# A change to a kernel

A Trainium2 kernel in raw Bass. Each change is traced through the code before it is run; then its result is given, and at the end why.

## The kernel

This version passes the check below. Parts that the changes do not touch are left out, as marked.

~~~python
from contextlib import ExitStack
import numpy as np
import concourse.bass as bass
from concourse import mybir
F32 = mybir.dt.float32
BF16 = mybir.dt.bfloat16
F32R = mybir.dt.float32r
ALU = mybir.AluOpType
ACT = mybir.ActivationFunctionType
AX = mybir.AxisListType
B, SQ, D, SK = 16, 56, 256, 1500
PAIRS = B // 2
SLOT = 64
TOKENS = B * SQ
# ... lines 15 to 17 left out
THIRD = SK // 3
HEADS = 16
ROUND = 12582912.0
# ... lines 21 to 35 left out
    inv = 1.0 / np.float32(10000.0) ** (np.arange(0, 128, 2, dtype=np.float32) / np.float32(128))
# ... lines 37 to 41 left out
class Tally:
    def __init__(self):
        self.n = 0
    def __call__(self):
        self.n += 1
        return self.n
class Stage:
    def __init__(self, nc, ctx, name, sems, kept="", side=None):
        self.nc, self.ctx, self.name, self.side = nc, ctx, name, side
# ... lines 51 to 55 left out
    def sb(self, name, shape, dt=F32):
        return self.ctx.enter_context(self.nc.sbuf_tensor(f"{self.name}_{name}", shape, dt, side=self.side))
    def ps(self, name, shape, dt=F32):
        return self.ctx.enter_context(self.nc.psum_tensor(f"{self.name}_{name}", shape, dt))
# ... lines 60 to 62 left out
        for n, after in zip(nums, nums[1:] + [None]):
# ... lines 64 to 69 left out
    def __init__(self, nc, ctx, name, weights, side=None):
        self.ctx = ctx
        self.st = Stage(nc, ctx, name, "weights_in", side=side)
# ... lines 73 to 95 left out
def every_row(source):
    return source.unsqueeze(0).to_broadcast([128, source.shape[0]])
# ... lines 98 to 115 left out
def spread(col, shape):
    return col.unsqueeze(2).to_broadcast([col.shape[0], col.shape[1], shape])
# ... lines 118 to 123 left out
    def __init__(self, st, i=""):
# ... lines 125 to 135 left out
    v.tensor_scalar(ln.var[:, :], ln.mv[:, 1:2], 1e-5, None, ALU.add).then_inc(s["var_ready"], 1)
# ... lines 137 to 140 left out
def layernorm_vector(v, s, step, ln, x_tile, n=0):
# ... lines 142 to 145 left out
    g.tensor_tensor(ln.rstd[:, :], ln.var[:, :], minus_half[:, 0:1], ALU.pow).then_inc(s["rstd_ready"], 1)
def transpose_pair(pe, out_bank, src, ident):
    pe.transpose(out_bank[:, 0:128], src[:, 0:128], ident)
    return pe.transpose(out_bank[:, 128:256], src[:, 128:256], ident)
def quantise_vector(v, s, step, src, scratch, q, scale, inv):
    v.tensor_reduce(scale, src, AX.X, ALU.max, apply_absolute_value=True).then_inc(s["v"], 1)
    v.wait_ge(s["v"], step())
    v.tensor_scalar(scale, scale, 1.0 / 127.0, 1e-8, ALU.mult, ALU.max).then_inc(s["v"], 1)
    v.wait_ge(s["v"], step())
    v.reciprocal(inv, scale).then_inc(s["v"], 1)
    v.wait_ge(s["v"], step())
    v.tensor_scalar(scratch, src, inv, ROUND, ALU.mult, ALU.add).then_inc(s["v"], 1)
    v.wait_ge(s["v"], step())
    v.tensor_scalar(scratch, scratch, ROUND, 127.0, ALU.subtract, ALU.min).then_inc(s["v"], 1)
    v.wait_ge(s["v"], step())
    v.tensor_scalar(q, scratch, -127.0, None, ALU.max).then_inc(s["q_ready"], 1)
class Banks:
    def __init__(self, st, name, count):
        self.tiles = [st.ps(f"{name}{j}", [128, 512]) for j in range(count)]
        self.filled_sems = [st.sem[f"filled_{name}{j}"] for j in range(count)]
        self.copied_sems = [st.sem[f"copied_{name}{j}"] for j in range(count)]
        self.order = {}
# ... lines 168 to 232 left out
def head_attention(nc, core, kind, w, gate):
    RING = 32
    with ExitStack() as ctx:
        st = Stage(nc, ctx, f"xh{kind}",
                   "stored v here high_done low_done q_high q_low keys_high "
                   "var_ready rstd_ready xn_ready q_ready q_rows neg_max exp_done weighed oT_ready divided added "
                   "ctx_in parts_out values_in0 values_in1 mask_in0 mask_in1 "
                   + bank_sems("s", 4) + " " + bank_sems("t", 3) + " " + bank_sems("o", 1))
        s = st.sem
        sb, tb, ob = Banks(st, "s", 4), Banks(st, "t", 3), Banks(st, "o", 1)
# ... lines 243 to 245 left out
        ctxT = st.sb("ctxT", [128, 2, SK])
# ... lines 247 to 257 left out
        row = st.sb("row", [128, D])
        mask = [st.sb(f"mask{i}", [128, SK if kind == 2 else 2 * THIRD]) for i in range(2 if kind == 2 else 1)]
        if kind == 2:
            keys_high, keys_low = (st.sb(n, [128, 2, SK], F32R) for n in ("keys_high", "keys_low"))
            wkvT_high, wkvT_low = (st.sb(n, [128, 2, 2, D], F32R) for n in ("wkvT_high", "wkvT_low"))
            wqT, woT = st.sb("wqT", [128, 2, D], BF16), st.sb("woT", [128, 2, D], BF16)
# ... lines 264 to 270 stand in the diff
        plan = heads_plan(kind)
        for op, at in plan:
# ... lines 273 to 288 left out
            if op in ("Y", "Y2", "Y3"):
# ... lines 290 to 302 stand in the diff
                    n = 0
                    def load(dst, src):
                        nonlocal n
                        n += 1
                        sy.dma_start(dst, src).then_inc(b["load"], 16)
# ... lines 308 to 334 stand in the diff
                        v.tensor_copy(mask[0][:, 2 * THIRD - SQ:2 * THIRD], c[:, C_ADD0:C_ADD0 + SQ]).then_inc(b["padded"], 1)
# ... lines 336 to 370 stand in the diff
            @block.sync
            def _(sy):
                def context_here(b):
                    if b < B:
                        sy.wait_ge(s["ctx_in"], 16 * (b + 1))
                        sy.sem_inc(s["here"], 1)
# ... lines 377 to 403 left out
            def _(pe):
# ... lines 405 to 424 left out
                def make_values(b, low, high):
                    for i in range(low, high):
                        bank, filled = sb.take(pe, ("v", b, i))
                        for j in range(2):
                            n = 2 * i + j
                            at = slice(n * KC, (n + 1) * KC)
                            parts = [pair for k in range(2) for pair in split_parts(
# ... lines 432 to 519 left out
            def _(v):
# ... lines 521 to 584 left out
                for op, m in plan:
# ... lines 586 to 597 left out
                    elif op == "K":
                        b, h = m
                        for j in range(3):
# ... lines 601 to 603 left out
                            v.scalar_tensor_tensor(out=keys_low[:, h, cols], in0=bank[:, 0:THIRD], scalar=bk_col[:, h:h + 1],
                                                   in1=whole(keys_high[:, h, cols]), op0=ALU.add,
                                                   op1=ALU.subtract).then_inc(copied, 1)
                    elif op == "QB":
                        v.wait_ge(s["q_high"], 2 * m + 2)
                        source = ln.xnT[:, :, :].rearrange("p k (b q) -> p (k b) q", b=2)
                        for h in range(2):
                            high, low = (x[m % 2][:, :, :, h, :].rearrange("p k b q -> p (k b) q") for x in (queries_high, queries_low))
                            v.scalar_tensor_tensor(out=low, in0=source, scalar=c[:, C_PAIR + h:C_PAIR + h + 1], in1=whole(high),
# ... lines 613 to 619 stand in the diff
                            bank, copied = sb.get(v, ("v", m[0], i))
# ... lines 621 to 626 left out
                    elif op == "X":
# ... lines 628 to 648 left out
            def _(a):
                def copy_pair(key, dst, bf=False):
                    bank, copied = sb.get(a, key)
                    src = bank[:, 0:128].bitcast(BF16) if bf else bank[:, 0:D]
# ... lines 653 to 728 left out
        st = Stage(nc, ctx, "xq", "v made var_ready rstd_ready xn_ready w_high w_low squared summed norm_ready scaled "
                                  "q_high q_low stored0 stored1 ctx_in padded mask_in " + bank_sems("s", 4) + " " + bank_sems("t", 4), side="right")
        s = st.sem
        sb, tb = Banks(st, "s", 4), Banks(st, "t", 4)
# ... lines 733 to 740 left out
        wq, bq_all = early.tensors["wq"], early.tensors["bq_all"]
# ... lines 742 to 881 left out
                        a.activation(parts[name][0][:, :, :], early.tensors[name][:, :, :], ACT.Copy).then_inc(s["w_high"], 1)
# ... lines 883 to 913 left out
        to, last = (b + i // 4, 1 - i // 4), (b, i // 4)
# ... lines 915 to 928 left out
        parts = {name: [weights.sb(f"{name}_{part}", [128, 2, 512], F32R) for part in ("high", "low")] for name in ("wk", "wv")}
        ctx_high, ctx_low = (weights.sb(n, [128, 2, SK], F32R) for n in ("ctx_high", "ctx_low"))
        mask = weights.sb("mask", [128, SK])
# ... lines 932 to 934 left out
        st = Stage(nc, ctx, "xg",
                   "made q_in0 q_in1 parts_in0 parts_in1 parts_in2 squared summed norm_ready scaled keys_high "
                   "neg_max exp_done recip p_ready weighed "
                   + bank_sems("s", 4) + " " + bank_sems("t", 3) + " " + bank_sems("o", 1))
        s = st.sem
        sb, tb, ob = Banks(st, "s", 4), Banks(st, "t", 3), Banks(st, "o", 1)
# ... lines 941 to 953 left out
        wo, bk_all = kept.tensors["wo"], kept.tensors["bk_all"]
        bv_col, kn_w = core.column("x3_bv"), core.column("x3_kn")
        plan = grouped_plan()
        for op, at in plan:
# ... lines 958 to 1225 left out
    v.tensor_reduce(scale, src, AX.X, ALU.max, apply_absolute_value=True).then_inc(s["v"], 1)
# ... lines 1227 to 1237 left out
def ffn_int8(nc, core, w, gate):
    INNER, TILES = 704, 8
    WIDE, HALF = 2 * INNER, INNER // 2
    UPS, DOWNS = chunks_of(WIDE), chunks_of(INNER)
    NU, ND = len(UPS), len(DOWNS)
    with ExitStack() as ctx:
        st = Stage(nc, ctx, "f0", "load scaled stored v up_ints down_ints q_ready var_ready rstd_ready xn_ready "
                                  "silu_done hidden most_copied added " + bank_sems("s", 4) + " " + bank_sems("t", 2) + " " + bank_sems("y", 1),
                   kept="up_scales down_scales")
        s = st.sem
        sb, tb, yb = Banks(st, "s", 4), Banks(st, "t", 2), Banks(st, "y", 1)
# ... lines 1249 to 1252 left out
        w_scale, w_inv = st.sb("w_scale", [128, NU + 2]), st.sb("w_inv", [128, NU + 2])
        up_all, down_all = st.sb("up_all", [128, WIDE]), st.sb("down_all", [128, D])
        scale, inv = st.sb("scale", [128, 2 * TILES]), st.sb("inv", [128, 2 * TILES])
        work = st.sb("work", [128, INNER])
        hidden, y = st.sb("hidden", [128, INNER]), st.sb("y", [128, D])
# ... lines 1258 to 1264 left out
            def _(sy):
                sy.dma_start(ups[:, :, :], w["gate_up"].rearrange("(k p) n -> p k n", p=128)).then_inc(s["load"], 16)
                sy.dma_start(downs[:, :, :], w["down"].rearrange("(k p) n -> p k n", p=128)).then_inc(s["load"], 16)
                for i, (first, last, columns, dst, arrived) in enumerate(((0, NU, WIDE, up_all, "up_scales"), (NU, NU + 2, D, down_all, "down_scales"))):
                    cols = slice(128 * first, 128 * first + columns)
                    sy.wait_ge(s["scaled"], i + 1)
                    sy.dma_start(w["scales"][cols].rearrange("(k p) -> p k", p=128), w_scale[:, first:last],
                                 allow_slow_non_contiguous=True).then_inc(s["stored"], 16)
                    sy.wait_ge(s["stored"], 16 * (i + 1))
                    sy.dma_start(dst[:, :], w["scales"][cols].unsqueeze(0).to_broadcast([128, columns])).then_inc(s[arrived], 16)
            @block.vector
            def _(v):
                step = Tally()
                v.wait_ge(s["load"], 32)
                quantise_many(v, s, step, ups[:, :, :], ups_int[:, :, :], w_scale[:, 0:NU], w_inv[:, 0:NU], s["up_ints"])
                quantise_many(v, s, step, downs[:, :, :], downs_int[:, :, :], w_scale[:, NU:NU + 2], w_inv[:, NU:NU + 2],
                              s["down_ints"])
# ... lines 1282 to 1385 left out
                            v.tensor_tensor(hidden[:, :], silu[u % 2][:, :], b_part[u % 2][:, :], ALU.mult).then_inc(s["hidden"], 1)
# ... lines 1387 to 1425 left out
                def _(g):
                    for op, u in plan:
                        if op == "norm":
                            ln = lns[u % 2]
                            layernorm_pool(g, s, ln, core.minus_half, u)
                            g.wait_ge(s["rstd_ready"], u + 1)
# ... lines 1432 to 1439 left out
        u, at = m // tile, m % tile
# ... lines 1441 to 1448 left out
def linear_attention(nc, core, w, gate, ahead):
    HV = D + 1
    PAIR = NKC // 2
    with ExitStack() as ctx:
        st = Stage(nc, ctx, "x1", "load keys_load ones weights_high low_weights high_done low_done var_ready rstd_ready xn_ready exp_q exp_g "
                                  "q_feature g_ready v exp_k cut_k kv_done taken kv_cut gated ctx_in0 ctx_in1 rows_in0 rows_in1 "
                   + bank_sems("s", 3) + " " + bank_sems("o", 4) + " " + bank_sems("t", 1))
        s = st.sem
        sb, ob, tb = Banks(st, "s", 3), Banks(st, "o", 4), Banks(st, "t", 1)
# ... lines 1458 to 1460 left out
        ctxT = [st.sb(f"ctxT{b}", [128, 2, SK]) for b in range(2)]
        ctx_rows = [st.sb(f"ctx_rows{b}", [KC, NKC, HV]) for b in range(2)]
        wqT, wgT, woT = (st.sb(n, [128, 2, D]) for n in ("wqT", "wgT", "woT"))
        wkvT = st.sb("wkvT", [128, 2, 2 * D])
# ... lines 1465 to 1490 left out
        with nc.Block() as block:
# ... lines 1492 to 1597 left out
            def _(v):
# ... lines 1599 to 1635 left out
                def divide(b):
# ... lines 1637 to 1640 left out
                    view = bank[r, 0:272].rearrange("p (h n) -> p h n", h=2)
# ... lines 1642 to 1734 left out
            def _(g):
                for op, m in plan:
                    if op == "L":
                        layernorm_pool(g, s, ln, core.minus_half, m)
                    elif op == "P":
                        g.wait_ge(s["exp_k"], m + 1)
                        g.tensor_scalar(k_exp[m % 4][:, :], k_exp[m % 4][:, :], 1.0, None, ALU.min).then_inc(s["cut_k"], 1)
        st.reset()
# ... lines 1743 to 1760 stand in the diff
        relu, hidden = ([st.sb(f"{n}{i}", [128, HID]) for i in range(2)] for n in ("relu", "hidden"))
        hid_high, hid_low = ([st.sb(f"{n}{i}", [128, HID // 128, 128], F32R) for i in range(2)] for n in ("hid_high", "hid_low"))
        ms, rstd, gated = (st.sb(n, [128, TILES]) for n in ("ms", "h_rstd", "gated"))
# ... lines 1764 to 1814 stand in the diff
                        mm = pe.transpose(view[:, i * 128:(i + 1) * 128], proj[:, k * HID + i * 128:k * HID + (i + 1) * 128],
                                          core.ident_bf[:, :])
                    mm.then_inc(tb.filled_sems[k], 1)
            @block.scalar
            def _(a):
                for i in range(8):
                    j, n = i % 4, i // 4
                    a.wait_ge(sb.filled_sems[j], n + 1)
                    a.activation(fcT[:, :, i * 128:(i + 1) * 128],
                                 sb.tiles[j][:, 0:128].bitcast(BF16).rearrange("p (k n) -> p k n", k=2),
                                 ACT.Copy).then_inc(sb.copied_sems[j], 1)
                for k in range(2):
                    a.wait_ge(tb.filled_sems[k], 1)
                    a.activation(projT[:, :, k * 128:(k + 1) * 128],
                                 tb.tiles[k][:, :].bitcast(BF16).rearrange("p (i n) -> p i n", i=8),
                                 ACT.Copy).then_inc(tb.copied_sems[k], 1)
# ... lines 1831 to 1948 left out
                def _(g):
                    for op, u in plan:
                        if op == "norm":
                            layernorm_pool(g, s, lns[u % 2], core.minus_half, u)
                            g.wait_ge(s["rstd_ready"], u + 1)
                        elif op == "turn":
                            g.wait_ge(s["ms_ready"], u + 1)
                            g.tensor_tensor(rstd[:, u:u + 1], ms[:, u:u + 1], core.minus_half[:, 0:1], ALU.pow).then_inc(s["h_rstd"], 1)
                            g.wait_ge(s["h_rstd"], u + 1)
# ... lines 1958 to 1960 left out
        self.experts, self.k, self.bias, self.normalise = experts, k, bias, normalise
# ... lines 1962 to 1998 left out
def store_weights(sy, s, t, router, dram, before=0):
# ... lines 2000 to 2011 left out
        ahead = [("V", u + 1, 0)] + [("R", u + 1, i) for i in range(9)] if u + 1 < tiles else []
        behind = [("A", u - 1, i) for i in range(4)] if u else []
        late = {n: [(op, u - 1, 0)] for n, op in ((0, "H2"), (1, "H3"), (2, "H1"), (4, "H4"), (7, "H5"))} if u else {}
        early = dict(zip(range(5), [[op] for op in norm(u + 2)] + [[("PT", u + 2, 0)]])) if u + 2 < tiles else {}
# ... lines 2016 to 2021 left out
        ahead = ahead[some:]
# ... lines 2023 to 2030 left out
def transformer_front(nc, core, w, residual, tokT, ahead):
    NH, KV, HD, TILES = 32, 4, 128, 8
    GROUPS = 1 + NH // 4
    with ExitStack() as ctx:
        st = Stage(nc, ctx, "f1a", "made v normed var_ready rstd_ready xn_ready squared ms_ready h_rstd h_ready half_done "
                                   "cos_done swapped turned rope masked exp_done p_ready routed x2_ready tok_ready stored "
                   + bank_sems("s", 4) + " " + bank_sems("t", 3) + " " + bank_sems("a", 1))
        s = st.sem
        sb, tb, ab = Banks(st, "s", 4), Banks(st, "t", 3), Banks(st, "a", 1)
# ... lines 2040 to 2044 left out
        wq, wo, wk, wv, wr, bias_all = (ahead.tensors[k] for k in ("wq", "wo", "wk", "wv", "wr", "bias_all"))
# ... lines 2046 to 2065 left out
            def _(sy):
                ahead.begin(sy)
                ahead.wait(sy)
            @block.vector
            def _(v):
                for tile in probs:
                    v.memset(tile[:, :, :, :], 0.0).then_inc(s["made"], 1)
                v.memset(outT[:, :, :, :], 0.0).then_inc(s["made"], 1)
# ... lines 2074 to 2100 left out
                def _(sy):
                    for u in range(TILES):
                        tb.copied(sy, ("wT", u))
                        store_weights(sy, s, t * TILES + u, router, w["f1_weights"], u)
# ... lines 2105 to 2355 left out
def router_front(nc, core, w, tokT):
    TILES = 8
    with ExitStack() as ctx:
# ... lines 2359 to 2367 left out
            def _(sy):
                sy.dma_start(wr[:, :, :], w["f3_gateT"].rearrange("(k p) n -> p k n", p=128)).then_inc(s["load"], 16)
                sy.dma_start(bias_all[:, :], w["L3_ffn_expert_bias"].unsqueeze(0).to_broadcast([128, 8])).then_inc(s["load"], 16)
                sy.wait_ge(s["load"], 32)
# ... lines 2372 to 2376 left out
        with nc.Fori(0, PAIRS // TILES) as t:
            with nc.Block() as block:
                @block.sync
                def _(sy):
                    for u in range(TILES):
                        tb.copied(sy, ("route", u))
                        store_weights(sy, s, t * TILES + u, router, w["f3_weights"], u)
# ... lines 2384 to 2421 left out
                def _(a):
                    for op, u in plan:
# ... lines 2424 to 2435 left out
                        elif op == "route":
                            if u:
                                a.wait_ge(s["stored"], 16 * u)
                            a.activation(router.weightsT[:, :], bank[0:8, 0:128], ACT.Copy).then_inc(copied, 1)
                @block.gpsimd
                def _(g):
                    for op, u in plan:
                        if op == "norm":
# ... lines 2444 to 2454 stand in the diff
        sums = [[st.ps(f"sum{o}{h}", [128, 512]) for h in range(2)] for o in range(2)]
# ... lines 2456 to 2459 left out
        wgu_high, wgu_low = ([st.sb(f"{n}{i}", [128, 2, 2 * 128], F32R) for i in range(3)] for n in ("wgu_high", "wgu_low"))
        wd_high, wd_low = ([st.sb(f"{n}{i}", [128, D], F32R) for i in range(3)] for n in ("wd_high", "wd_low"))
        tok_high, tok_low = (st.sb(n, [128, 2, TOKENS], F32R) for n in ("tok_high", "tok_low"))
        a_part = [st.sb(f"a_part{i}", [128, HALF]) for i in range(2)]
        b_part = [st.sb(f"b_part{i}", [128, HALF]) for i in range(2)]
# ... lines 2465 to 2470 stand in the diff
            sb.number(("a", n), ("b", n))
        sb.number(*[("y", i) for i in range(PAIRS)])
        def arrived(eng, x):
# ... lines 2474 to 2483 stand in the diff
                        sy.wait_ge(s["wgu_low"], x - RING + 1)
                        sy.wait_ge(s["wd_low"], x - RING + 1)
                        sb.copied(sy, ("b", 2 * (x - RING) + 1))
                    sy.dma_start(wgu[i][:, :, :], wgu_dram[e].rearrange("(k p) n -> p k n", p=128)).then_inc(arrives, 16)
# ... lines 2488 to 2493 stand in the diff
                    x, h = jobs[n]
                    pe.wait_ge(s["wgu_low"], x + 1)
                    half = slice(h * HALF, (h + 1) * HALF)
                    for m, key in enumerate((("a", n), ("b", n))):
                        bank, filled = sb.take(pe, key)
                        cols = slice(m * 128, (m + 1) * 128)
                        pairs = [pair for k in range(2) for pair in split_parts(
                            wgu_high[x % 3][:, k, cols], wgu_low[x % 3][:, k, cols], tok_high[:, k, half], tok_low[:, k, half])]
# ... lines 2502 to 2538 left out
            def _(v):
                def wgu_parts(x):
                    v.wait_ge(s["wgu_high"], x + 1)
                    v.tensor_tensor(wgu_low[x % 3][:, :, :], wgu[x % RING][:, :, :], whole(wgu_high[x % 3][:, :, :]),
                                    ALU.subtract).then_inc(s["wgu_low"], 1)
                def wd_parts(x):
                    v.wait_ge(s["wd_high"], x + 1)
                    v.tensor_tensor(wd_low[x % 3][:, :], wd[x % RING][:, :], whole(wd_high[x % 3][:, :]), ALU.subtract).then_inc(s["wd_low"], 1)
# ... lines 2547 to 2552 stand in the diff
                    v.tensor_tensor(tok_low[:, k, :], token_columns(k), whole(tok_high[:, k, :]), ALU.subtract).then_inc(s["tok_low"], 1)
                wd_parts(0)
                v.memset(yT[:, :, :, :, :], 0.0).then_inc(s["padded"], 1)
                for n, (x, h) in enumerate(jobs):
                    part = slice(h * HALF, (h + 1) * HALF)
# ... lines 2558 to 2563 left out
                    if n >= 2:
                        v.wait_ge(s["act_ready"], n - 1)
                    if scale_gate and x:
                        bank, done = sb.get(v, ("a", n))
                        v.tensor_tensor(a_part[n % 2][:, :], bank[:, 0:HALF], weight[x % RING][:, part], ALU.mult).then_inc(done, 1)
                    bank, done = sb.get(v, ("b", n))
                    if x:
# ... lines 2571 to 2576 stand in the diff
                    v.scalar_tensor_tensor(out=core.x[:, i, :], in0=bank[:, 0:D], scalar=core.gates[:, gate:gate + 1],
                                           in1=core.x[:, i, :], op0=ALU.mult, op1=ALU.add).then_inc(done, 1)
            @block.scalar
            def _(a):
                def wgu_parts(x):
# ... lines 2582 to 2584 left out
                    a.activation(wgu_high[x % 3][:, :, :], wgu[x % RING][:, :, :], ACT.Copy).then_inc(s["wgu_high"], 1)
# ... lines 2586 to 2622 left out
            def _(g):
                for n, (x, h) in enumerate(jobs):
                    g.wait_ge(s["silu_done"], n + 1)
                    sb.copied(g, ("b", n))
                    if n >= 2:
# ... lines 2628 to 2639 stand in the diff
        router_front(nc, core, w, tokT)
        experts(nc, core, "f3b", gate, tokT, None, w["f3_w13T"], w["f3_w2T"], w["f3_weights"], 8, True)
COLUMNS = {"f1_ln1": ("L1_ffn_ln1_w", 2), "f1_ln2": ("L1_ffn_ln2_w", 2),
           "x2_bk": ("L2_xattn_bk", 2), "x2_bv": ("L2_xattn_bv", 2), "x3_bv": ("L3_xattn_bv", 4),
# ... lines 2644 to 2657 left out
def program(nc, A, out, scratch, stages):
    with ExitStack() as ctx:
# ... lines 2660 to 2665 stand in the diff
            s = st.sem
            with nc.Block() as block:
                @block.sync
                def _(sy):
                    sy.dma_start(core.consts[:, :], A["consts"]).then_inc(s["load"], 16)
                    sy.dma_start(core.columns[:, :], A["columns"]).then_inc(s["load"], 16)
                    sy.dma_start(core.gates[:, :], A["gates"]).then_inc(s["load"], 16)
                    sy.dma_start(core.x[:, :, :], A["x"].rearrange("t p n -> p t n")).then_inc(s["load"], 16)
                @block.vector
                def _(v):
                    v.memset(core.minus_half[:, :], -0.5).then_inc(s["made"], 1)
                    v.memset(core.minus_one[:, :], -1.0).then_inc(s["made"], 1)
                @block.scalar
                def _(a):
                    a.wait_ge(s["load"], 64)
                    a.activation(core.ident_bf[:, :], core.consts[:, C_IDENT:C_IDENT + 128], ACT.Copy).then_inc(s["made"], 1)
                    a.activation(core.gates[:, :], core.gates[:, :], ACT.Tanh).then_inc(s["made"], 1)
            st.reset()
        if "x0" in stages:
            head_attention(nc, core, 0, {"ctxT": A["ctxT"], "ctx": A["ctx"]}, 0)
        if "f0" in stages:
            ffn_int8(nc, core, {"gate_up": A["L0_ffn_w_gate_up"], "down": A["L0_ffn_w_down"], "scales": scratch["f0_scales"]}, 4)
        with ExitStack() as after:
            ahead = front_weights(nc, after, A) if "f1" in stages else None
            if "x1" in stages:
# ... lines 2691 to 2708 stand in the diff
            token_moe(nc, core, {**A, **scratch}, 7)
        with ExitStack() as last:
            st = Stage(nc, last, "last", "written")
            with nc.Block() as block:
                @block.sync
                def _(sy):
                    sy.dma_start(out.rearrange("t p n -> p t n"), core.x[:, :, :]).then_inc(st.sem["written"], 16)
                    sy.wait_ge(st.sem["written"], 16)
# ... lines 2717 to 2742 left out
def kernel(**inputs):
# ... lines 2744 to 2747 left out
    A = {k: nc.dram_tensor(k, v.shape, mybir.dt.from_np(v.dtype), kind="ExternalInput").ap() for k, v in arrays.items()}
    scratch = {"f0_scales": nc.dram_tensor("f0_scales", (13 * 128,), F32, kind="Internal").ap(),
               "x2_scales": nc.dram_tensor("x2_scales", (2 * D,), F32, kind="Internal").ap(),
               "f1_weights": nc.dram_tensor("f1_weights", (32, B * SQ), F32, kind="Internal").ap(),
               "f3_weights": nc.dram_tensor("f3_weights", (8, B * SQ), F32, kind="Internal").ap()}
# ... lines 2753 to 2757 left out
~~~

## The check

Each version is built for the chip and then run in the instruction-level simulator with its race detector on. The run must end, and the outputs must be finite and agree with the reference within bounds. A version can fail by a data race, a semaphore race, a deadlock, NaN or inf, wrong values, a read of memory that it has not written, or a refusal by the build. The simulator fills memory that was never written with NaN and refuses most reads of bytes that still belong to an earlier tile. The race detector takes semaphore waits and drains, with what follows from them, as order. Queue order serves between TensorE's matmuls and transposes, except in the row-tile case below; on another engine it does not order a compute instruction's write after an earlier compute instruction's read, whatever the distance. It also counts as data races, when nothing orders them, two engines on one PSUM bank and 32-partition quadrant, reads included; two matmuls from different row tiles of one tiling mode into one bank and quadrant; and two Pool instructions in which different Q7 cores both read or both write the same 16 partitions, the cores being counted from each operand's start partition. A wait on an engine's compute instruction covers its earlier compute instructions. Most reads of SBUF or PSUM bytes last written under another tensor's name are refused, padding included.

## Change 1, to the kernel above

~~~diff
--- before.py
+++ after.py
@@ -264,7 +264,6 @@
             xq = st.sb("xq", [128, D], BF16)
             xqT = st.sb("xqT", [128, 2, 128], BF16)
             scale, inv = st.sb("scale", [128, 1]), st.sb("inv", [128, 1])
-            w_scale = st.sb("w_scale", [128, 4])
             sq_all, so_all = st.sb("sq_all", [128, D]), st.sb("so_all", [128, D])
             bq_all, bo_all, bv_all = st.sb("bq_all", [128, D]), st.sb("bo_all", [128, D]), st.sb("bv_all", [128, D])
             bk_col = core.column("x2_bk")
@@ -290,13 +289,11 @@
                 sb.number(({"Y": "o", "Y2": "oqT", "Y3": "y"}[op], at))
         quantised = {key: n + 1 for n, key in enumerate(key for key in plan if key[0] in ("LE", "Y"))}
         with ExitStack() as setup:
-            before = Stage(nc, setup, f"xw{kind}", "load w_ready padded filled copied q_ready v scales_done w_high low_done")
+            before = Stage(nc, setup, f"xw{kind}", "load ints_in kv_in padded filled copied w_high low_done")
             b = before.sem
             if kind == 2:
                 wkvT = setup.enter_context(nc.sbuf_tensor("xh2_wkvT", [128, 2, 2, D], F32))
-                wq_row = setup.enter_context(nc.sbuf_tensor("xh2_wq_row", [128, 2, D], F32))
-                wo_row = setup.enter_context(nc.sbuf_tensor("xh2_wo_row", [128, 2, D], F32))
-                w_int = setup.enter_context(nc.sbuf_tensor("xh2_w_int", [128, D], BF16))
+                w_int = setup.enter_context(nc.sbuf_tensor("xh2_w_int", [128, 2, 2, D], BF16))
             with nc.Block() as block:
                 @block.sync
                 def _(sy):
@@ -308,27 +305,19 @@
                     if kind == 0:
                         sy.dma_start(ctxT[:, :, :], w["ctxT"][0]).then_inc(s["ctx_in"], 16)
                     if kind == 2:
-                        load(wq_row[:, :, :], w["wq"].rearrange("(k p) n -> p k n", p=128))
-                        load(wo_row[:, :, :], w["wo"].rearrange("(k p) n -> p k n", p=128))
-                        sy.wait_ge(b["load"], 16 * n)
-                        sy.sem_inc(b["w_ready"], 1)
+                        sy.dma_start(w_int[:, :, :, :].rearrange("p i k n -> p i (k n)"),
+                                     w["ints"][0:2].rearrange("i p n -> p i n")).then_inc(b["ints_in"], 16)
                         for i, name in enumerate(("wkT", "wvT")):
-                            load(wkvT[:, i, :, :], w[name].rearrange("(k p) n -> p k n", p=128))
+                            sy.dma_start(wkvT[:, i, :, :], w[name].rearrange("(k p) n -> p k n", p=128)).then_inc(b["kv_in"], 16)
                         sy.dma_start(ctxT[:, :, :], w["ctxT"][0]).then_inc(s["ctx_in"], 16)
+                        sy.dma_start(sq_all[:, :], every_row(w["scales"][0:D])).then_inc(s["stored"], 16)
+                        sy.dma_start(so_all[:, :], every_row(w["scales"][D:2 * D])).then_inc(s["stored"], 16)
                         load(bq_all[:, :], every_row(w["bq"]))
                         load(bo_all[:, :], every_row(w["bo"]))
                         load(bv_all[:, :], every_row(w["bv"]))
                     sy.wait_ge(b["load"], 16 * n)
-                    if kind == 2:
-                        sy.wait_ge(b["scales_done"], 1)
-                        sy.dma_start(w["scales"].rearrange("(k p) -> p k", p=128), w_scale[:, :],
-                                     allow_slow_non_contiguous=True).then_inc(s["stored"], 16)
-                        sy.wait_ge(s["stored"], 16)
-                        sy.dma_start(sq_all[:, :], every_row(w["scales"][0:D])).then_inc(s["stored"], 16)
-                        sy.dma_start(so_all[:, :], every_row(w["scales"][D:2 * D])).then_inc(s["stored"], 16)
                 @block.vector
                 def _(v):
-                    step = Tally()
                     v.memset(outT[:, :, :], 0.0).then_inc(b["padded"], 1)
                     if kind == 0:
                         v.memset(mask[0][:, 0:2 * THIRD - SQ], 0.0).then_inc(b["padded"], 1)
@@ -336,35 +325,25 @@
                     else:
                         for tile in mask:
                             v.memset(tile[:, :], 0.0).then_inc(b["padded"], 1)
-                        v.wait_ge(b["w_ready"], 1)
-                        for i, (src, k) in enumerate(((wq_row, 0), (wq_row, 1), (wo_row, 0), (wo_row, 1))):
-                            if i:
-                                v.wait_ge(b["filled"], i)
-                            quantise_vector(v, b, step, src[:, k, :], src[:, k, :], w_int[:, :],
-                                            w_scale[:, i:i + 1], inv[:, 0:1])
-                            v.wait_ge(b["q_ready"], i + 1)
-                        v.sem_inc(b["scales_done"], 1)
                         v.wait_ge(b["w_high"], 1)
                         v.tensor_tensor(wkvT_low[:, :, :, :], wkvT[:, :, :, :], whole(wkvT_high[:, :, :, :]),
                                         ALU.subtract).then_inc(b["low_done"], 1)
                 if kind == 2:
                     @block.tensor
                     def _(pe):
-                        view = sb.tiles[0][:, 0:128].bitcast(BF16)
+                        pe.wait_ge(b["ints_in"], 16)
                         for i in range(4):
-                            pe.wait_ge(b["q_ready"], i + 1)
-                            if i:
-                                pe.wait_ge(b["copied"], i)
-                            transpose_pair(pe, view, w_int, core.ident_bf[:, :]).then_inc(b["filled"], 1)
+                            transpose_pair(pe, sb.tiles[i][:, 0:128].bitcast(BF16), w_int[:, i // 2, i % 2, :],
+                                           core.ident_bf[:, :]).then_inc(b["filled"], 1)
                     @block.scalar
                     def _(a):
-                        view = sb.tiles[0][:, 0:128].bitcast(BF16).rearrange("p (k n) -> p k n", k=2)
+                        a.wait_ge(b["kv_in"], 32)
+                        a.activation(wkvT_high[:, :, :, :], wkvT[:, :, :, :], ACT.Copy).then_inc(b["w_high"], 1)
                         for i in range(4):
+                            view = sb.tiles[i][:, 0:128].bitcast(BF16).rearrange("p (k n) -> p k n", k=2)
                             a.wait_ge(b["filled"], i + 1)
                             a.activation((wqT, woT)[i // 2][:, :, (i % 2) * 128:(i % 2 + 1) * 128], view,
                                          ACT.Copy).then_inc(b["copied"], 1)
-                        a.wait_ge(b["load"], 16 * 7)
-                        a.activation(wkvT_high[:, :, :, :], wkvT[:, :, :, :], ACT.Copy).then_inc(b["w_high"], 1)
             before.reset()
         soft = [st.sb(f"soft{i}", [128, SK]) for i in range(8)]
         with nc.Block() as block:
@@ -613,7 +592,7 @@
                                                    op0=ALU.mult, op1=ALU.subtract).then_inc(s["q_low"], 1)
                     elif op == "Q2":
                         if m == 0:
-                            v.wait_ge(s["stored"], 48)
+                            v.wait_ge(s["stored"], 32)
                         scaled_product(("q", m), sq_all, bq_all, s["q_rows"])
                     elif op == "V":
                         for i in range(m[1] + 1, m[2], 2):
@@ -1743,18 +1722,14 @@
 def ffn_ternary(nc, core, w, gate, ahead):
     HID, GROUP, TILES = 1024, 64, 8
     with ExitStack() as ctx:
-        st = Stage(nc, ctx, "f2", "load v ints var_ready rstd_ready xn_ready x_high turned hidden summed ms_ready "
+        st = Stage(nc, ctx, "f2", "load proj_load v var_ready rstd_ready xn_ready x_high turned hidden summed ms_ready "
                                   "h_rstd " + bank_sems("s", 4) + " " + bank_sems("t", 2) + " " + bank_sems("y", 2))
         s = st.sem
         sb, tb, yb = Banks(st, "s", 4), Banks(st, "t", 2), Banks(st, "y", 2)
         ident = core.consts[:, C_IDENT:C_IDENT + 128]
         lns = [LayernormBuffers(st, i) for i in range(2)]
         NG = 2 * HID // GROUP
-        row = {"fc": st.sb("fc_row", [128, NG, GROUP]), "proj": st.sb("proj_row", [128, NG, GROUP])}
-        short = {k: st.sb(f"{k}_bf", [128, NG, GROUP], BF16) for k in row}
-        tern = {k: st.sb(f"{k}_tern", [128, NG, GROUP], BF16) for k in row}
-        mean, inv = st.sb("mean", [128, NG]), st.sb("inv", [128, NG])
-        mean_bf = st.sb("mean_bf", [128, NG], BF16)
+        tern = {k: st.sb(f"{k}_tern", [128, NG, GROUP], BF16) for k in ("fc", "proj")}
         fcT, projT = st.sb("fcT", [128, 2, HID], F32R), st.sb("projT", [128, HID // 128, D], F32R)
         xn_high, xn_low = ([st.sb(f"{n}{i}", [128, 2, 128], F32R) for i in range(2)] for n in ("xn_high", "xn_low"))
         junk = st.sb("junk", [128, HID])
@@ -1764,51 +1739,25 @@
         with nc.Block() as block:
             @block.sync
             def _(sy):
-                sy.dma_start(row["fc"][:, :, :].rearrange("p g n -> p (g n)").rearrange("p (k n) -> p k n", k=8),
-                             w["fc"].rearrange("(k p) n -> p k n", p=128)).then_inc(s["load"], 16)
-                sy.dma_start(row["proj"][:, :, :].rearrange("p g n -> p (g n)").rearrange("p (k n) -> p k n", k=2),
-                             w["proj"].rearrange("(k p) n -> p k n", p=128)).then_inc(s["load"], 16)
+                for i, (k, arrives) in enumerate((("fc", "load"), ("proj", "proj_load"))):
+                    sy.dma_start(tern[k][:, :, :].rearrange("p g n -> p (g n)").rearrange("p (c n) -> p c n", n=512),
+                                 w["ternary"][2 + 4 * i:6 + 4 * i].rearrange("c p n -> p c n")).then_inc(s[arrives], 16)
                 if ahead is not None:
                     ahead.begin(sy)
-                sy.wait_ge(s["load"], 32)
-            @block.vector
-            def _(v):
-                step = Tally()
-                v.wait_ge(s["load"], 32)
-                for k in ("fc", "proj"):
-                    f, h = row[k][:, :, :], short[k][:, :, :]
-                    v.tensor_copy(h, f).then_inc(s["v"], 1)
-                    v.wait_ge(s["v"], step())
-                    v.tensor_reduce(mean[:, :], h, AX.X, ALU.add, apply_absolute_value=True).then_inc(s["v"], 1)
-                    v.wait_ge(s["v"], step())
-                    v.tensor_scalar(mean_bf[:, :], mean[:, :], 1.0 / GROUP, None, ALU.mult).then_inc(s["v"], 1)
-                    v.wait_ge(s["v"], step())
-                    v.tensor_scalar(mean_bf[:, :], mean_bf[:, :], 1e-8, None, ALU.max).then_inc(s["v"], 1)
-                    v.wait_ge(s["v"], step())
-                    v.reciprocal(inv[:, :], mean_bf[:, :]).then_inc(s["v"], 1)
-                    v.wait_ge(s["v"], step())
-                    v.tensor_tensor(h, h, spread(inv[:, :], GROUP), ALU.mult).then_inc(s["v"], 1)
-                    v.wait_ge(s["v"], step())
-                    v.tensor_scalar(f, h, ROUND, None, ALU.add).then_inc(s["v"], 1)
-                    v.wait_ge(s["v"], step())
-                    v.tensor_scalar(f, f, ROUND, 1.0, ALU.subtract, ALU.min).then_inc(s["v"], 1)
-                    v.wait_ge(s["v"], step())
-                    v.tensor_scalar(f, f, -1.0, None, ALU.max).then_inc(s["v"], 1)
-                    v.wait_ge(s["v"], step())
-                    v.tensor_tensor(tern[k][:, :, :], f, spread(mean_bf[:, :], GROUP), ALU.mult).then_inc(s["ints"], 1)
-                    v.wait_ge(s["ints"], 1 if k == "fc" else 2)
+                sy.wait_ge(s["load"], 16)
+                sy.wait_ge(s["proj_load"], 16)
             @block.tensor
             def _(pe):
                 fc = tern["fc"][:, :, :].rearrange("p g n -> p (g n)")
                 proj = tern["proj"][:, :, :].rearrange("p g n -> p (g n)")
-                pe.wait_ge(s["ints"], 1)
+                pe.wait_ge(s["load"], 16)
                 for i in range(8):
                     j, n = i % 4, i // 4
                     if n:
                         pe.wait_ge(sb.copied_sems[j], n)
                     transpose_pair(pe, sb.tiles[j][:, 0:128].bitcast(BF16), fc[:, i * D:(i + 1) * D],
                                    core.ident_bf[:, :]).then_inc(sb.filled_sems[j], 1)
-                pe.wait_ge(s["ints"], 2)
+                pe.wait_ge(s["proj_load"], 16)
                 for k in range(2):
                     view = tb.tiles[k][:, :].bitcast(BF16)
                     for i in range(8):
@@ -2444,11 +2393,13 @@
                             layernorm_pool(g, s, lns[u % 2], core.minus_half, u)
                             g.wait_ge(s["rstd_ready"], u + 1)
             st.reset()
-def experts(nc, core, name, gate, tokT, residual, wgu_dram, wd_dram, weights_dram, count, scale_gate):
+def experts(nc, core, name, gate, tokT, residual, wgu_dram, wd_dram, weights_dram, count, scale_gate, later=None):
     HALF = TOKENS // 2
     RING, LAG = 6, 2
+    INTS, CHUNKS, GROUP = 2, 10, 64
     with ExitStack() as ctx:
-        st = Stage(nc, ctx, name, "tok_high tok_low padded wgu_high wgu_low wd_high wd_low silu_done act_ready act_high act_low "
+        st = Stage(nc, ctx, name, "later_in0 later_in1 later_v later_ready later_out0 later_out1 later_scales tok_high tok_low padded wgu_high wgu_low wd_high wd_low "
+                                  "silu_done act_ready act_high act_low "
                                   "down_done summed drained " + bank_sems("s", 4) + " " + " ".join(f"weights_in{i}" for i in range(RING)))
         s = st.sem
         sb = Banks(st, "s", 4)
@@ -2465,6 +2416,12 @@
         act = [st.sb(f"act{i}", [128, HALF]) for i in range(2)]
         act_high, act_low = ([st.sb(f"{n}{i}", [128, HALF], F32R) for i in range(2)] for n in ("act_high", "act_low"))
         yT = st.sb("yT", [128, 2, PAIRS, 2, SLOT])
+        if later is not None:
+            later_row = [st.sb(f"later_row{i}", [128, 512]) for i in range(2)]
+            later_short = st.sb("later_short", [128, 512], BF16)
+            later_done = [st.sb(f"later_done{i}", [128, 512], BF16) for i in range(2)]
+            later_scale, later_inv = st.sb("later_scale", [128, 2 * INTS]), st.sb("later_inv", [128, 8])
+            later_mean, later_mean_bf = st.sb("later_mean", [128, 8]), st.sb("later_mean_bf", [128, 8], BF16)
         order = [count] + list(range(count))
         jobs = [(x, h) for x in range(count + 1) for h in range(2)]
         for n in range(len(jobs)):
@@ -2474,10 +2431,39 @@
             eng.wait_ge(s[f"weights_in{x % RING}"], 16 * sum(2 if e == 0 else 3 for e in range(x % RING, x + 1, RING)))
         def token_columns(k):
             return tokT[:, k, :, :, :].rearrange("p t b q -> p (t b q)")
+        def later_piece(n):
+            return ((n - 4) // 6, (n - 4) % 6 // 2) if later is not None and 4 <= n < 4 + 6 * CHUNKS and n % 2 == 0 else (None, None)
         with nc.Block() as block:
             @block.sync
             def _(sy):
+                def later_load(t):
+                    if t < INTS:
+                        src = w_later[("wq", "wo")[t]].rearrange("(k p) n -> p k n", p=128)
+                        dst = later_row[t % 2][:, :].rearrange("p (k n) -> p k n", k=2)
+                    elif t < INTS + 4:
+                        at = 2 * (t - INTS)
+                        src = w_later["fc"].rearrange("(k p) n -> p k n", p=128)[:, at:at + 2, :]
+                        dst = later_row[t % 2][:, :].rearrange("p (k n) -> p k n", k=2)
+                    else:
+                        k, at = divmod(t - INTS - 4, 2)
+                        src = w_later["proj"].rearrange("(k p) n -> p k n", p=128)[:, k, at * 512:(at + 1) * 512]
+                        dst = later_row[t % 2][:, :]
+                    sy.dma_start(dst, src).then_inc(s[f"later_in{t % 2}"], 16)
+                def later_store(t):
+                    sy.wait_ge(s["later_ready"], t + 1)
+                    sy.dma_start(later["made"][t], later_done[t % 2][:, :]).then_inc(s[f"later_out{t % 2}"], 16)
+                    if t == INTS - 1:
+                        sy.dma_start(later["scales"].rearrange("(k p) -> p k", p=128), later_scale[:, :],
+                                     allow_slow_non_contiguous=True).then_inc(s["later_scales"], 16)
+                    if t + 2 < CHUNKS:
+                        later_load(t + 2)
+                w_later = later
                 for x, e in enumerate(order):
+                    if later is not None and x == 2:
+                        later_load(0)
+                        later_load(1)
+                    if later is not None and x >= 11 and (x - 11) % 3 == 0:
+                        later_store((x - 11) // 3)
                     i = x % RING
                     arrives = s[f"weights_in{i}"]
                     if x >= RING:
@@ -2488,6 +2474,12 @@
                     sy.dma_start(wd[i][:, :], wd_dram[e]).then_inc(arrives, 16)
                     if x:
                         sy.dma_start(weight[i][:, :], weights_dram[e:e + 1, :].to_broadcast([128, TOKENS])).then_inc(arrives, 16)
+                if later is not None:
+                    for t in range((len(order) - 12) // 3 + 1, CHUNKS):
+                        later_store(t)
+                    for i in range(2):
+                        sy.wait_ge(s[f"later_out{i}"], 16 * (CHUNKS // 2))
+                    sy.wait_ge(s["later_scales"], 16)
             @block.tensor
             def _(pe):
                 def up(n):
@@ -2547,6 +2539,41 @@
                 def act_parts(n):
                     v.wait_ge(s["act_high"], n + 1)
                     v.tensor_tensor(act_low[n % 2][:, :], act[n % 2][:, :], whole(act_high[n % 2][:, :]), ALU.subtract).then_inc(s["act_low"], 1)
+                step = Tally()
+                def settled(mm):
+                    mm.then_inc(s["later_v"], 1)
+                    v.wait_ge(s["later_v"], step())
+                def integers(t, piece):
+                    f, q = (x[t % 2][:, :].rearrange("p (k n) -> p k n", k=2) for x in (later_row, later_done))
+                    cols = slice(2 * t, 2 * t + 2)
+                    if piece == 0:
+                        v.wait_ge(s[f"later_in{t % 2}"], 16 * (t // 2 + 1))
+                        settled(v.tensor_reduce(later_scale[:, cols], f, AX.X, ALU.max, apply_absolute_value=True))
+                        settled(v.tensor_scalar(later_scale[:, cols], later_scale[:, cols], 1.0 / 127.0, 1e-8, ALU.mult, ALU.max))
+                        settled(v.reciprocal(later_inv[:, 0:2], later_scale[:, cols]))
+                    elif piece == 1:
+                        for k in range(2):
+                            settled(v.tensor_scalar(f[:, k, :], f[:, k, :], later_inv[:, k:k + 1], ROUND, ALU.mult, ALU.add))
+                    else:
+                        settled(v.tensor_scalar(f, f, ROUND, 127.0, ALU.subtract, ALU.min))
+                        v.tensor_scalar(q, f, -127.0, None, ALU.max).then_inc(s["later_ready"], 1)
+                def ternary(t, piece):
+                    f, h, q = (x[:, :].rearrange("p (g n) -> p g n", n=GROUP) for x in (later_row[t % 2], later_short, later_done[t % 2]))
+                    if piece == 0:
+                        v.wait_ge(s[f"later_in{t % 2}"], 16 * (t // 2 + 1))
+                        settled(v.tensor_copy(h, f))
+                        settled(v.tensor_reduce(later_mean[:, :], h, AX.X, ALU.add, apply_absolute_value=True))
+                        settled(v.tensor_scalar(later_mean_bf[:, :], later_mean[:, :], 1.0 / GROUP, None, ALU.mult))
+                    elif piece == 1:
+                        settled(v.tensor_scalar(later_mean_bf[:, :], later_mean_bf[:, :], 1e-8, None, ALU.max))
+                        settled(v.reciprocal(later_inv[:, :], later_mean_bf[:, :]))
+                        settled(v.tensor_tensor(h, h, spread(later_inv[:, :], GROUP), ALU.mult))
+                        settled(v.tensor_scalar(f, h, ROUND, None, ALU.add))
+                    else:
+                        settled(v.tensor_scalar(f, f, ROUND, 1.0, ALU.subtract, ALU.min))
+                        settled(v.tensor_scalar(f, f, -1.0, None, ALU.max))
+                        v.wait_ge(s[f"later_out{t % 2}"], 16 * (t // 2))
+                        v.tensor_tensor(q, f, spread(later_mean_bf[:, :], GROUP), ALU.mult).then_inc(s["later_ready"], 1)
                 wgu_parts(0)
                 for k in range(2):
                     v.wait_ge(s["tok_high"], k + 1)
@@ -2571,6 +2598,9 @@
                         v.tensor_tensor(b_part[n % 2][:, :], bank[:, 0:HALF], weight[x % RING][:, part], ALU.mult).then_inc(done, 1)
                     else:
                         v.tensor_copy(b_part[n % 2][:, :], bank[:, 0:HALF]).then_inc(done, 1)
+                    t, piece = later_piece(n)
+                    if t is not None:
+                        (integers if t < INTS else ternary)(t, piece)
                 act_parts(len(jobs) - 1)
                 for i in range(PAIRS):
                     bank, done = sb.get(v, ("y", i))
@@ -2628,12 +2658,12 @@
                         g.wait_ge(s["act_low"], n - 1)
                     g.tensor_tensor(act[n % 2][:, :], a_part[n % 2][:, :], b_part[n % 2][:, :], ALU.mult).then_inc(s["act_ready"], 1)
         st.reset()
-def transformer_moe(nc, core, w, gate, ahead):
+def transformer_moe(nc, core, w, gate, ahead, later):
     with ExitStack() as ctx:
         residual = ctx.enter_context(nc.sbuf_tensor("f1_residual", [128, PAIRS, D], F32))
         tokT = ctx.enter_context(nc.sbuf_tensor("f1_tokT", [128, 2, PAIRS, 2, SQ], F32))
         transformer_front(nc, core, w, residual, tokT, ahead)
-        experts(nc, core, "f1b", gate, tokT, residual, w["f1_wgu"], w["f1_wd"], w["f1_weights"], 32, False)
+        experts(nc, core, "f1b", gate, tokT, residual, w["f1_wgu"], w["f1_wd"], w["f1_weights"], 32, False, later)
 def token_moe(nc, core, w, gate):
     with ExitStack() as ctx:
         tokT = ctx.enter_context(nc.sbuf_tensor("f3_tokT", [128, 2, PAIRS, 2, SQ], F32))
@@ -2660,6 +2690,8 @@
         def sb(name, shape, dt=F32):
             return ctx.enter_context(nc.sbuf_tensor(name, shape, dt))
         core = Core(sb)
+        later = {"wq": A["L2_xattn_wq"], "wo": A["L2_xattn_wo"], "fc": A["L2_ffn_W_fc"], "proj": A["L2_ffn_W_proj"],
+                 "scales": scratch["x2_scales"], "made": nc.dram_tensor("later_made", (10, 128, 512), BF16, kind="Internal").ap()}
         parts = nc.dram_tensor("ctx_parts", (2, B, 128, 2, SK), F32, kind="Internal").ap()
         with ExitStack() as first:
             st = Stage(nc, first, "first", "load made")
@@ -2691,18 +2723,18 @@
                 linear_attention(nc, core, {"ctxT": A["ctxT"], "ctx": A["ctx"], "WqT": A["x1_WqT"], "WgT": A["x1_WgT"], "bg": A["L1_xattn_bg"],
                                             "WkvT": A["x1_WkvT"], "WoT": A["x1_WoT"]}, 1, ahead)
             if "f1" in stages:
-                transformer_moe(nc, core, {**A, **scratch}, 5, ahead)
+                transformer_moe(nc, core, {**A, **scratch}, 5, ahead, later)
                 ahead.end()
         if "x2" in stages:
-            head_attention(nc, core, 2, {"parts": parts, "ctxT": A["ctxT"], "mask": A["mask_BxSxS2_ff0"], "bv": A["L2_xattn_bv"], "wq": A["L2_xattn_wq"],
-                                          "wkT": A["x2_wkT"], "wvT": A["x2_wvT"], "wo": A["L2_xattn_wo"],
+            head_attention(nc, core, 2, {"parts": parts, "ctxT": A["ctxT"], "mask": A["mask_BxSxS2_ff0"], "bv": A["L2_xattn_bv"], "ints": later["made"],
+                                          "wkT": A["x2_wkT"], "wvT": A["x2_wvT"],
                                           "bq": A["L2_xattn_bq"], "bo": A["L2_xattn_bo"], "scales": scratch["x2_scales"]}, 2)
         with ExitStack() as after:
             kept = kept_weights(nc, after, A) if "x3" in stages else None
             before = after.enter_context(ExitStack())
             early = early_weights(nc, before, A) if "x3" in stages else None
             if "f2" in stages:
-                ffn_ternary(nc, core, {"fc": A["L2_ffn_W_fc"], "proj": A["L2_ffn_W_proj"]}, 6, early)
+                ffn_ternary(nc, core, {"ternary": later["made"]}, 6, early)
             if "x3" in stages:
                 grouped_attention(nc, core, {"parts": parts, "mask": A["mask_1xSxS2_ff0"]}, 3, early, kept)
         if "f3" in stages:
~~~

### Trace

1. Hunks in order.
- x2 drops `w_scale`. The `before` stage gets `ints_in kv_in` and loses `w_ready q_ready v scales_done`. `wq_row`/`wo_row` go, and `w_int` becomes [128,2,2,256] BF16.
- x2 sync loads `w_int` from `w["ints"][0:2]`, the kv weights on `kv_in`, and `sq_all`/`so_all` straight from `scales`.
- x2 vector loses quantising, PE uses four banks, and scalar does the kv copy first. The Q2 wait goes from 48 to 32.
- f2 loads `tern` from chunks 2..9, on `load` and `proj_load`. The vector program and `ints` go.
- `experts` gets seven semaphores, the `later_*` tiles, loads and stores on sync, and pieces on vector.
- `transformer_moe` and `program` pass `later`, and there is a DRAM tensor `later_made` (10,128,512) BF16.

2. Piece schedule. count = 32, so `order` has 33 entries and `jobs` 66. `later_piece(n)` is active for even n from 4 to 62. n=4,6,8 give t=0 pieces 0,1,2; n=34,36,38 give t=5; n=58,60,62 give t=9. All ten chunks get three pieces. Stores stand at x=11,14,...,32 for t=0..7, and the tail is `range((33 - 12) // 3 + 1, 10)` = 8,9. No chunk is missed or stored twice.

3. Can sync block vector for ever? `later_store(t)` at x=11+3t waits for `later_ready` t+1, which vector raises at n=8+6t, job x=4+3t. By then sync has issued the weights up to x=10+3t, six entries further than that job. In the other direction, vector at n=4+6t waits for load t (t≥2), which follows store t-2 at x=5+3t. Before that point sync needs at most `wgu_low` 3t-1, `wd_low` 3t-1, bank b of job 6t-3, and `later_ready` t-1, which comes at n=6t-4. All precede n=4+6t. For t=9 the load follows store 7 at x=32, whose latest weight gate (x=31) asks for 26, while vector stands at n=58, x=29. The lookahead of the left-out vector lines is not visible; `wgu_high[x % 3]` bounds it at about two entries, within the six. No cycle is found.

4. Row buffers. Load t+2 overwrites `later_row[t%2]` after `sy.wait_ge(s["later_ready"], t + 1)`. That increment sits on chunk t's last vector instruction, which reads f, and it covers the earlier ones. Loads 0 and 1 land in fresh tiles. Vector's wait is 16*(t//2+1): t=0 16, t=5 48, t=9 80. Only one load is in flight per semaphore, so no partial completion of another can fill the count.

5. Output buffers. Chunks 0 and 1 write `later_done` for the first time. Chunk 2 waits for `later_out0` ≥16 (store 0), chunk 5 for `later_out1` ≥32 (stores 1,3), chunk 9 for 64 (stores 1,3,5,7). Store t is issued only after that wait, so increments do not mix. The last waits are 80 on each, five stores apiece.

6. Is a small tile rewritten before an unfenced read ends? The last ternary instruction reads `later_mean_bf` and is not `settled`. Chunk t+1 rewrites it in its third instruction, but `settled(v.tensor_copy(h, f))` comes first and waits on a younger vector instruction, which covers the older. For `later_short`, its last reader `settled(v.tensor_scalar(f, h, ROUND, ...))` was fenced. `later_inv` is read under `settled` in both paths. Each dependent pair within a chunk also has a wait between; the two piece-1 integer instructions touch different k.

7. Is `later_scale` stable for its DMA? Store 1 follows `later_ready` 2; columns 2:4 were written at n=10 with fences, and nothing writes them later. `sy.wait_ge(s["later_scales"], 16)` ends it before the stage does.

8. Values of the integers. Columns 2t+k give wq0, wq1, wo0, wo1, as the removed `w_scale[:, i:i + 1]` did. The reduce over [128,2,256] yields [128,2]. The clamp sequence matches `quantise_vector`: multiply and add ROUND, subtract and min, max with -127.

9. Values of the ternary chunks. fc chunk c holds row blocks 2c and 2c+1, each 256 long; flat position 512c equals the old (k n) position. proj chunk 6+j uses k=j//2 and half j%2, so its flat start is 1024k+512at = 512j. Groups of 64 do not cross a chunk. The view `(c n)` with n=512 on the 2048-element `tern` reproduces the old order, and BF16 goes to BF16, so no cast is asked of a sync DMA. The steps are the old ones through the same dtypes.

10. DRAM order. Stage f1b's sync waits for all stores before its program ends, and x2 and f2 read in later blocks under the same tensor. `later_made` 0..9 is fully written, and so are all 512 entries of `x2_scales`.

11. x2 transposes. PE waits for `ints_in` 16. Transpose i goes to bank i, and scalar reads bank i after `filled` i+1, so PE and scalar are on different banks and no refill needs `copied`. `w_int[:, i // 2, i % 2, :]` is [128,256], sliced legally by `transpose_pair`. Each BF16 output run is 128 long, unit step and 4-byte aligned, which the Trainium skill (PSUM) gives as landing at its own address. `filled` reaches 4, as scalar expects.

12. x2 kv path. The two DMAs on `kv_in` sum to 32 and the wait is for the full sum. Vector reads `wkvT` after `w_high`, which follows scalar's wait. `stored` gets exactly two DMAs, so 32 means both `sq_all` and `so_all` have landed. Three `load` calls give n=3, and sync waits for 48. The stale `16 * 7` wait left with its block. The first reader of `so_all` is on left-out lines; the 32 wait at Q2 m=0 covers both on vector.

13. f2 waits. PE waits for `load` 16 and `proj_load` 16, each with a single DMA. The bank waits in the transposes are unchanged. `s["v"]` is no longer raised in set-up; the main block's tally is left out. Set-up also raises each of `sb.filled_sems` to 2, as before. No printed line uses `ints`.

14. Space. f1b grows by 2·2048+1024+2·1024+16+32+32+16 = 7264 bytes per partition before padding. The ring, parts, token tiles, `act`, `yT`, x, residual and the core tables come to roughly 126 KB; the weights held by `ahead` have unseen dtypes, so the total cannot be formed. The seven semaphores are few against the 256 on the core, of which some are reserved.

15. Weighing. No certain fault was met. The riskiest new access is the reuse of `later_done[t % 2]` at t≥2, closed by `v.wait_ge(s[f"later_out{t % 2}"], 16 * (t // 2))`. Next is the overwrite of `later_row`, closed by the `later_ready` wait. What remains open is space in f1b beside `ahead`, and the left-out main block of f2. The forecast is a pass.

Verdict before the run: it passes the check (chance of passing: 86 in 100).

### Result

The version passed the check. It also gave the right result on a Trainium2 chip.

## Why change 1 passed

A near version failed with a semaphore race:

~~~text
SemaphoreRace: DVE (I-21036) waits for semaphore $143 f1b_later_out >= 32, which can be met by SP (I-19125) (incremented it to 32) and also by SP (I-19126) (incremented it to 48): on hardware the wait may pass after either.
~~~

From that version to this one (the hunks that bear on the fault; 3 others are left out):

~~~diff
--- before.py
+++ after.py
@@ -2399,5 +2399,5 @@
     INTS, CHUNKS, GROUP = 2, 10, 64
     with ExitStack() as ctx:
-        st = Stage(nc, ctx, name, "later_in0 later_in1 later_v later_ready later_out tok_high tok_low padded wgu_high wgu_low wd_high wd_low "
+        st = Stage(nc, ctx, name, "later_in0 later_in1 later_v later_ready later_out0 later_out1 later_scales tok_high tok_low padded wgu_high wgu_low wd_high wd_low "
                                   "silu_done act_ready act_high act_low "
                                   "down_done summed drained " + bank_sems("s", 4) + " " + " ".join(f"weights_in{i}" for i in range(RING)))
@@ -2452,8 +2452,8 @@
                 def later_store(t):
                     sy.wait_ge(s["later_ready"], t + 1)
-                    sy.dma_start(later["made"][t], later_done[t % 2][:, :]).then_inc(s["later_out"], 16)
+                    sy.dma_start(later["made"][t], later_done[t % 2][:, :]).then_inc(s[f"later_out{t % 2}"], 16)
                     if t == INTS - 1:
                         sy.dma_start(later["scales"].rearrange("(k p) -> p k", p=128), later_scale[:, :],
-                                     allow_slow_non_contiguous=True).then_inc(s["later_out"], 16)
+                                     allow_slow_non_contiguous=True).then_inc(s["later_scales"], 16)
                     if t + 2 < CHUNKS:
                         later_load(t + 2)
@@ -2478,5 +2478,7 @@
                     for t in range((len(order) - 12) // 3 + 1, CHUNKS):
                         later_store(t)
-                    sy.wait_ge(s["later_out"], 16 * (CHUNKS + 1))
+                    for i in range(2):
+                        sy.wait_ge(s[f"later_out{i}"], 16 * (CHUNKS // 2))
+                    sy.wait_ge(s["later_scales"], 16)
             @block.tensor
             def _(pe):
@@ -2571,5 +2573,5 @@
                         settled(v.tensor_scalar(f, f, ROUND, 1.0, ALU.subtract, ALU.min))
                         settled(v.tensor_scalar(f, f, -1.0, None, ALU.max))
-                        v.wait_ge(s["later_out"], 16 * t)
+                        v.wait_ge(s[f"later_out{t % 2}"], 16 * (t // 2))
                         v.tensor_tensor(q, f, spread(later_mean_bf[:, :], GROUP), ALU.mult).then_inc(s["later_ready"], 1)
                 wgu_parts(0)
~~~

The easiest place to break is the reuse of `later_done[t % 2]`. Vector writes chunk t there, so the store of chunk t-2 must have finished reading it. What keeps it right is `v.wait_ge(s[f"later_out{t % 2}"], 16 * (t // 2))` on a semaphore per slot. Chunk 2 waits for 16 on `later_out0`, which only store 0 has raised. Store 2 cannot be issued before chunk 2's own `later_ready`.

The near version put every store, and the scales DMA, on one `later_out`. Stores 0 and 1 and the scales DMA bring it to 16, 32 and 48. Chunk 2 waited for `16 * t`, that is 32. The message names I-19125 (to 32) and I-19126 (to 48) as both able to meet that wait; they are likely store 1 and the scales DMA. Either the increment of store 1 or that of the scales DMA can therefore fill the count, and the wait does not show which of the two has landed. The deciding rule is in the message and in the Trainium skill (DMA): two DMAs in flight on one semaphore can meet a wait for less than their total before the earlier one has landed, and the skill's cure is one semaphore per slot in flight. The scales DMA now has `later_scales`, and the closing waits are 80, 80 and 16. The near version on a chip: not run.

The trace in hindsight. Step 5 decided it: it took `later_out0` and `later_out1` apart, found 16 for chunk 2, 32 for chunk 5 and 64 for chunk 9, and showed that the next store on a slot is issued only after the wait. Recounted, these hold, as do step 2's pieces up to n=62, step 4's 80, and step 14's 7264 bytes. Steps 3, 12, 13 and 14 leaned on left-out lines: vector's lookahead, the first reader of `so_all`, the main block of f2, and the dtypes held by `ahead`. The pass settles that f1b fits, that no deadlock arises and that f2's main block does not need the removed vector program.

To carry over. When DMA stores are moved behind a running loop with two buffers, check for each wait that only the DMAs it needs can bring its semaphore to that value. An extra DMA on the same semaphore, such as a single store of scales, breaks that count when it is ordered neither after the wait nor after the DMAs that the wait counts.
